# A change to a kernel

A Trainium2 kernel in raw Bass. Each change is traced through the code before it is run; then its result is given, and at the end why.

## The inputs

From the reference program:

~~~python
kernel_name = 'mk_adj_preln_d2_adj_256_422be1'
~~~

The reference program's inputs, by name, type and shape:

~~~text
x: float32 [64, 256, 256]
adj: float32 [64, 256, 256]
L0_gnn_W: float32 [256, 256]
L0_gnn_b: float32 [256]
L1_gnn_w_se: float32 [3, 256]
L1_gnn_b_se: float32 [3]
L1_gnn_conv1_w: float32 [256, 256, 1]
L1_gnn_bn1_g: float32 [256]
L1_gnn_bn1_b: float32 [256]
L1_gnn_bn1_m: float32 [256]
L1_gnn_bn1_v: float32 [256]
L1_gnn_conv2_w: float32 [256, 256, 17]
L1_gnn_bn2_g: float32 [256]
L1_gnn_bn2_b: float32 [256]
L1_gnn_bn2_m: float32 [256]
L1_gnn_bn2_v: float32 [256]
L1_gnn_w_msg: float32 [256, 256]
L1_gnn_b_msg: float32 [256]
L1_gnn_w_ih: float32 [768, 512]
L1_gnn_b_ih: float32 [768]
L1_gnn_w_hh: float32 [768, 256]
L1_gnn_b_hh: float32 [768]
~~~

## The kernel

This version passes the check below. Parts that the changes do not touch are left out, as marked.

~~~python
from contextlib import ExitStack
import numpy as np
import concourse.bass as bass
from concourse import mybir
F32 = mybir.dt.float32
F32R = mybir.dt.float32r
ACT = mybir.ActivationFunctionType
ALU = mybir.AluOpType
AX_X = mybir.AxisListType.X
NT = 32
EPS = 1e-5
TINY = 1e-30
# ... lines 13 to 32 left out
class Queues:
    def __init__(self, nc, ctx):
        self.nc, self.ctx = nc, ctx
        self.q = {e: [] for e in ("sync", "scalar", "vector", "gpsimd", "tensor")}
        self.sems, self.count = {}, {}
        self.seen = {e: {} for e in self.q}
    def wait(self, eng, after):
        for name, v in after:
            if self.seen[eng].get(name, 0) < v:
                self.seen[eng][name] = v
                self.q[eng].append(lambda e, s=self.sems[name], v=v: e.wait_ge(s, v))
    def op(self, eng, name, build, after=(), inc=1):
        self.wait(eng, after)
        if name is None:
            self.q[eng].append(build)
            return None
        if name not in self.sems:
            self.sems[name] = self.ctx.enter_context(self.nc.semaphore(name.replace(".", "_")))
            self.count[name] = 0
        self.count[name] += inc
        self.q[eng].append(lambda e, s=self.sems[name]: build(e).then_inc(s, inc))
        return name, self.count[name]
    def run(self, eng, e):
        for build in self.q[eng]:
            build(e)
def gnn_kernel(nc, x, adj, w0t, w1mt, wset, wgt, w2r, bc, cols, ftab, gtab, eye, out):
    NB = x.shape[0]
    NP, NG = NB // 2, NB // 4
    x_v = x.rearrange("b (t p) c -> b p t c", p=128)
# ... lines 62 to 68 stand in the diff
        Q = Queues(nc, ctx)
        op = Q.op
        def sb(scope, name, shape, dt=F32):
            return scope.enter_context(nc.sbuf_tensor(name, shape, dt))
        P = [ctx.enter_context(nc.psum_tensor(f"P{i}", [128, 512], F32)) for i in range(8)]
        held = [[] for _ in P]
        turn = [0]
        def bank():
            k = turn[0] % 8
            turn[0] += 1
            return k, held[k]
        def mm3(lhs, rhs, o, first, last, pairs):
            steps = [(l, r) for l, r in pairs]
            n = 3 * len(steps)
            i = 0
            for l, r in steps:
                for a, c in ((0, 0), (0, 1), (1, 0)):
                    yield (lhs[a][l], rhs[c][r], o, first and i == 0, last and i == n - 1)
                    i += 1
        def products(name, steps, after):
            Q.wait("tensor", after)
            steps = list(steps)
            for i, (l, r, o, start, stop) in enumerate(steps):
                done = op("tensor", name if i == len(steps) - 1 else None,
                          lambda e, l=l, r=r, o=o, start=start, stop=stop:
                          e.matmul(o, l, r, start=start, stop=stop, skip_group_check=True))
            return done
        def turns(name, steps, after):
            Q.wait("tensor", after)
            for i, (o, a) in enumerate(steps):
                done = op("tensor", name if i == len(steps) - 1 else None,
                          lambda e, o=o, a=a: e.transpose(o, a, ident[:, :]))
            return done
        def act(name, o, i, func, after, bias=0.0, scale=1.0):
            return op("scalar", name, lambda e: e.activation(o, i, func, bias=bias, scale=scale), after)
        def copy(name, o, i, after):
            return op("scalar", name, lambda e: e.copy(o, i), after)
        def tt(name, o, a, b, alu, after, eng="vector"):
            return op(eng, name, lambda e: e.tensor_tensor(o, a, b, alu), after)
        def ts(name, o, a, s1, s2, op0, op1, after, eng="vector"):
            if op1 is None:
                return op(eng, name, lambda e: e.tensor_scalar(o, a, s1, None, op0), after)
            return op(eng, name, lambda e: e.tensor_scalar(o, a, s1, s2, op0, op1), after)
        def stt(name, o, a, s, b, op0, op1, after):
            return op("vector", name, lambda e: e.scalar_tensor_tensor(
                out=o, in0=a, scalar=s, in1=b, op0=op0, op1=op1), after)
# ... lines 115 to 125 stand in the diff
        wse = [sb(p1, f"wse{h}", [128, 2, 128], F32R) for h in "hl"]
        b0 = sb(p1, "b0", [128, 256])
# ... lines 128 to 193 stand in the diff
                odd[j] = eo1[:, :] if j == 1 else r2[:, 9 - j, :]
# ... lines 195 to 201 stand in the diff
                    if f < lo_f:
                        continue
                    parts = []
                    for par in range(2):
                        terms = [(src[j], float(fun(2 * np.pi * f * j / NT)))
                                 for j in range(9) if j % 2 == par and j in src]
                        if f in (0, 8):
                            terms = [(s, round(c)) for s, c in terms]
                        terms = [(s, float(c)) for s, c in terms if c != 0.0]
                        parts.append(terms)
                    both = f not in (8,)
                    if fun is np.cos:
# ... lines 214 to 216 left out
                    if not both:
                        dst = [wf2[:, lo_slot, :]]
                        terms = parts[0] + parts[1]
                        t = ts("f.t", dst[0], terms[0][0], terms[0][1], None, ALU.mult, None, [t])
                        yield
                        for s, c in terms[1:]:
                            t = stt("f.t", dst[0], s, c, dst[0], ALU.mult, ALU.add, [t])
                            yield
                        continue
                    for par in range(2):
                        d = tab[par][:, :]
                        s, c = parts[par][0] if parts[par] else (None, None)
                        t = ts("f.t", d, s, c, None, ALU.mult, None, [t])
                        yield
                        for s, c in parts[par][1:]:
                            t = stt("f.t", d, s, c, d, ALU.mult, ALU.add, [t])
                            yield
                    t1 = tt("f.t", wf2[:, lo_slot, :], tab[0][:, :], tab[1][:, :], ALU.add, [t])
                    yield
                    if fun is np.cos:
                        t = tt("f.t", wf2[:, hi_slot, :], tab[0][:, :], tab[1][:, :], ALU.subtract, [t1])
                    else:
# ... lines 239 to 259 stand in the diff
        ax = [[sb(p1, f"ax{h}{i}", [128, 512], F32R) for h in "hl"] for i in range(1)]
        nm = [[sb(p1, f"nm{h}{i}", [128, 512], F32R) for h in "hl"] for i in range(1)]
        sm = [sb(p1, f"sm{i}", [128, 64]) for i in range(2)]
# ... lines 263 to 298 stand in the diff
            T["hdhi", b] = copy("hdhi", hdx[z][0][:, :, :], hd[:, :, :], tk(("hd", b), ("agg", b - 2)))
            T["hdlo", b] = tt("hdlo", hdx[z][1][:, :, :], hd[:, :, :], hdx[z][0][:, :, :], ALU.subtract,
                              tk(("hdhi", b), ("agg", b - 2)), eng="gpsimd")
        def halves(tag, b, pair, k, after, wait):
            T[tag + "hi", b] = copy(tag + "hi", pair[0], P[k][:, :], [after] + wait)
            T[tag + "lo", b] = tt(tag + "lo", pair[1], P[k][:, :], pair[0], ALU.subtract,
# ... lines 305 to 328 stand in the diff
        def out0(b):
            s, z, smt = b % 3, b % 2, sm[b % 2]
            k, free = bank()
            steps = []
            for n in range(2):
                steps += mm3([{f: h[:, f * 256 + n * 128:f * 256 + n * 128 + 128] for f in range(2)} for h in ag[0]],
# ... lines 335 to 352 stand in the diff
        def xn_turn(b):
            z = b % 2
            k, free = bank()
            t = T["xnt", b] = turns("xnt", [(P[k][:, c * 256 + i * 128:c * 256 + i * 128 + 128],
                                             xn[:, i, c * 128:c * 128 + 128])
                                            for c in range(2) for i in range(2)], free + tk(("xn", b)))
            T["xt", b] = copy("xt", xt[z][:, :], P[k][:, :], [t] + tk(("sxt", b - 2), ("xxlo", b - 2)))
# ... lines 360 to 397 stand in the diff
            steps = [(uu[z][0:96, m * 128:m * 128 + 128], vv[z][0:96, :], P[k][:, m * 256:m * 256 + 256], True, True)
                     for m in range(2)]
# ... lines 400 to 406 stand in the diff
        def nmp(b):
            z = b % 2
# ... lines 409 to 453 stand in the diff
        wg = [sb(ctx, f"wg{h}", [128, 6, 768], F32R) for h in "hl"]
        ft = [sb(ctx, f"ft{h}", [128, 320], F32R) for h in "hl"]
        gt = sb(ctx, "gt", [128, 64])
        xf = sb(ctx, "xf", [128, 2, 16, 3, 4, 16])
        stage = ExitStack()
        st_wg = sb(stage, "st_wg", [128, 4, 768])
# ... lines 460 to 467 stand in the diff
        nmx = [sb(ctx, f"nmx{h}", [128, 2, 512], F32R) for h in "hl"]
        xct = sb(ctx, "xct", [128, 2, 256])
        xcx = [sb(ctx, f"xcx{h}", [128, 2, 2, 256], F32R) for h in "hl"]
        tr = sb(ctx, "tr", [128, 512])
        tz = sb(ctx, "tz", [128, 512])
        gn = sb(ctx, "gn", [128, 512])
        nn = sb(ctx, "nn", [128, 512])
        oo = sb(ctx, "oo", [128, 2, 2, 256])
        x2l = [sb(ctx, f"x2l{i}", [128, 512]) for i in range(1)]
        osb = [sb(ctx, f"osb{i}", [128, 512]) for i in range(1)]
        t_f = load("ld.ft", st_ft[:, :], ftab)
        t_g = load("ld.gt", gt[:, :], gtab)
        _, t_ft = split("ft", ft[0][:, :], ft[1][:, :], st_ft[:, :], [t_f])
        def gru_weights():
            for c in range(6):
                t = load(f"ld.wg{c % 4}", st_wg[:, c % 4, :], wgt.rearrange("(k p) n -> k p n", p=128)[c],
# ... lines 484 to 492 stand in the diff
            for h in range(2):
                T[f"lnm{h}", p] = load(f"ld.nm{h}", nmx[h][:, :, :].bitcast(F32),
# ... lines 495 to 511 stand in the diff
                held[k] = tk(("xf", b))
                T["xfn", b] = ts("xfn", xf[:, c, :, 0, j, :], xf[:, c, :, 2, j, :], -1.0, None, ALU.mult, None,
                                 wait + tk(("xf", b)))
        def freq(g, u):
            f4, o = u // 2, u % 2
            k, free = bank()
            steps = []
            for i in range(4):
                f = 4 * f4 + i
                mov = [xf[:, c, f, :, :, :].rearrange("p q b t -> p (q b t)") for c in range(2)]
                w = lambda slot, c: wf[:, slot, c, o * 128:o * 128 + 128]
                r = P[k][:, i * 128:i * 128 + 128]
                if f == 0:
                    steps += [(w(0, c), mov[c][:, 64:128], r[:, 0:64], c == 0, c == 1) for c in range(2)]
                    steps += [(w(16, c), mov[c][:, 128:192], r[:, 64:128], c == 0, c == 1) for c in range(2)]
                else:
                    for c in range(2):
                        steps += [(w(f, c), mov[c][:, 64:192], r, c == 0, False),
                                  (w(16 + f, c), mov[c][:, 0:128], r, False, c == 1)]
            t = T["frq", g] = products("frq", steps, free + [t_wf] + tk(*[("xf", 4 * g + j) for j in range(4)],
# ... lines 532 to 534 left out
            wait = [t] + tk(("ytt", 4 * g - 1))
            if u % 2:
                T["yfv", g] = op("vector", "yfv", lambda e: e.tensor_copy(dst, src), wait)
                held[k] = [T["yfv", g]]
            else:
                T["yfa", g] = copy("yfa", dst, src, wait)
                held[k] = [T["yfa", g]]
        def idft(b):
            g, j, p, i = b // 4, b % 4, b // 2, b % 2
            toks = []
            for a in range(2):
                k, free = bank()
                steps = []
                for q in range(2):
                    for o in range(2):
                        w = 16 * j + 8 * a + 4 * q
                        src = yf[:, o, w:w + 4, :, :].rearrange("p t q f -> p (t q f)")
                        steps.append((P[k][:, q * 256 + o * 128:q * 256 + o * 128 + 128], src))
                t = T["ytt", b] = turns("ytt", steps, free + tk(("yfa", g), ("yfv", g)))
                dst = yt[0][:, 2 * a:2 * a + 2, :].rearrange("p q o -> p (q o)")
                wait = [t] + tk(("idf", b - 1))
                if a:
                    t = op("vector", "yt1", lambda e, dst=dst, k=k: e.tensor_copy(dst, P[k][:, :]), wait)
                else:
                    t = copy("yt0", dst, P[k][:, :], wait)
                held[k] = [t]
                toks.append(t)
            T["yt", b] = toks
        def idft2(b):
            g, j, p, i = b // 4, b % 4, b // 2, b % 2
            k, free = bank()
            steps = [(yt[0][:, q, o * 128:o * 128 + 128], gt[:, :],
# ... lines 567 to 569 left out
            for o in range(2):
                t2 = stt("xct", xct[:, o, :], P[k][:, o * 256:o * 256 + 256], b2[:, o:o + 1],
# ... lines 572 to 582 left out
        def gru(p):
# ... lines 584 to 587 left out
            for o in range(2):
                def gate(name, n, blocks, after):
                    k, free = bank()
# ... lines 591 to 597 left out
                t_g2 = act("gn", gn[:, :], P[kh][:, :], ACT.Identity, [th] + tk(("nn", p, 1 - o)), scale=0.5,
                           bias=hn_b[:, o:o + 1])
                held[kh] = [t_g2]
                kr, t = gate("g.r", 0, [4, 5, 2, 3, 0, 1], of_xn + of_nm + of_xc)
                t_r = act("tr", tr[:, :], P[kr][:, :], ACT.Tanh, [t] + tk(("e", p, 1 - o)), scale=0.5,
                          bias=hrz[:, o:o + 1])
# ... lines 604 to 608 left out
                t_n = T["nn", p, o] = act("nn", nn[:, :], gn[:, :], ACT.Tanh, [t] + tk(("oo", p, 1 - o)),
                                          bias=n_b[:, o:o + 1])
                kz, t = gate("g.z", 1, [4, 5, 2, 3, 0, 1], [])
                T["gru", p] = t
                t_z = act("tz", tz[:, :], P[kz][:, :], ACT.Tanh, [t] + tk(("oo", p, 1 - o)), scale=0.5,
                          bias=hrz[:, 2 + o:3 + o])
# ... lines 615 to 623 left out
        def out1(b):
            p, i = b // 2, b % 2
            T["lx2", b] = load("ld.x2", x2l[0][:, :], x2_d[b], tk(("osb", b - 1)))
            k, free = bank()
            steps = [(P[k][:, t * 256 + o * 128:t * 256 + o * 128 + 128], oo[:, o, i, t * 128:t * 128 + 128])
                     for t in range(2) for o in range(2)]
            t = T["ot", b] = turns("ot", steps, free + tk(("oo", p, 0), ("oo", p, 1)))
            T["osb", b] = tt("osb", osb[0][:, :], P[k][:, :], x2l[0][:, :], ALU.add, [t] + tk(("lx2", b), ("so", b - 1)))
            held[k] = [T["osb", b]]
            T["so", b] = load("st.out", out_v[b], osb[0][:, :].rearrange("p (t c) -> p t c", t=2), tk(("osb", b)))
# ... lines 634 to 637 left out
        for b in range(4):
            dft(b)
            if b + 2 < NB:
# ... lines 641 to 643 left out
        for g in range(NG):
            more = g + 1 < NG
            load_pair(2 * g + 1)
            for u in range(8):
                freq(g, u)
                if g and u in (2, 4):
                    out1(4 * g - 2 + (u - 2) // 2)
            split_xn(2 * g)
            for h in range(2):
# ... lines 653 to 663 stand in the diff
                        out1(4 * g + 1)
                    idft2(b)
                gru(p)
                if p + 1 < NP:
                    load_nm(p + 1)
                if h == 0:
                    split_xn(p + 1)
                    if p + 2 < NP:
                        load_pair(p + 2)
        out1(NB - 2)
        out1(NB - 1)
        Q.wait("sync", [(n, v) for n, v in Q.count.items() if n.startswith("st.")])
        block = ctx.enter_context(nc.Block())
        @block.sync
        def _(e):
            Q.run("sync", e)
        @block.scalar
        def _(e):
            Q.run("scalar", e)
        @block.vector
        def _(e):
            Q.run("vector", e)
        @block.gpsimd
        def _(e):
            Q.run("gpsimd", e)
        @block.tensor
        def _(e):
            Q.run("tensor", e)
def kernel(**inputs):
    import concourse.bacc as bacc
    from concourse.bass_utils import run_bass_kernel_spmd
    a = {k: np.asarray(v) for k, v in inputs.items()}
    rows = lambda v: np.broadcast_to(v[None, :], (128, 256))
    wse = np.zeros((256, 128), np.float32)
    bse = np.zeros((128, 1), np.float32)
    for base in (0, 32, 64):
        wse[:, base:base + 3] = a["L1_gnn_w_se"].T
        bse[base:base + 3, 0] = a["L1_gnn_b_se"]
    by_part = lambda v: v.reshape(-1, 128).T
    arrays = {
        "x": a["x"],
        "adj": a["adj"],
        "w0t": a["L0_gnn_W"].T,
# ... lines 707 to 719 stand in the diff
    }
    arrays = {f"in_{k}": np.ascontiguousarray(v) for k, v in arrays.items()}
    nc = bacc.Bacc("TRN2", target_bir_lowering=False, num_devices=1)
    args = [nc.dram_tensor(n, v.shape, mybir.dt.from_np(v.dtype), kind="ExternalInput").ap()
            for n, v in arrays.items()]
    out = nc.dram_tensor("out", a["x"].shape, F32, kind="ExternalOutput").ap()
    gnn_kernel(nc, *args, out)
    r = run_bass_kernel_spmd(nc, [arrays], core_ids=[0])
    return r.results[0]["out"]
~~~

## The check

Each version is built for the chip and then run in the instruction-level simulator with its race detector on. The run must end, and the outputs must be finite and agree with the reference within bounds. A version can fail by a data race, a semaphore race, a deadlock, NaN or inf, wrong values, a read of memory that it has not written, or a refusal by the build. The simulator fills memory that was never written with NaN and refuses most reads of bytes that still belong to an earlier tile.

## Change 1, to the kernel above

~~~diff
--- before.py
+++ after.py
@@ -62,7 +62,7 @@
     adj_v = adj.rearrange("b (t p) m -> b p t m", p=128)
     out_v = out.rearrange("b (t p) c -> b p t c", p=128)
     x2_d = nc.dram_tensor("x2_d", (NB, 128, 512), F32, kind="Internal").ap()
-    h1_d = nc.dram_tensor("h1_d", (NB, 128, 512), F32, kind="Internal").ap()
+    h1_d = nc.dram_tensor("h1_d", (NB, 2, 128, 2, 256), F32, kind="Internal").ap()
     xn_d = nc.dram_tensor("xn_d", (NP, 128, 2, 2, 256), F32, kind="Internal").ap()
     nm_d = nc.dram_tensor("nm_d", (NP, 2, 128, 2, 2, 256), F32, kind="Internal").ap()
     with ExitStack() as ctx:
@@ -115,11 +115,11 @@
         def load(name, o, i, after=()):
             return op("sync", name, lambda e: e.dma_start(o, i), after, inc=16)
         ident = sb(ctx, "ident", [128, 128])
-        col = sb(ctx, "col", [128, 24])
+        col = sb(ctx, "col", [128, 32])
         cold = sb(ctx, "cold", [128, 24])
         wf = sb(ctx, "wf", [128, 32, 2, 256])
         t_ident = load("ld.ident", ident[:, :], eye[:, 0:128])
-        t_col = load("ld.col", col[:, 0:21], cols)
+        t_col = load("ld.col", col[:, 0:29], cols)
         p1 = ExitStack()
         w0 = [sb(p1, f"w0{h}", [128, 2, 256], F32R) for h in "hl"]
         w1m = [sb(p1, f"w1m{h}", [128, 2, 512], F32R) for h in "hl"]
@@ -128,66 +128,82 @@
         b1m = sb(p1, "b1m", [128, 512])
         s2 = sb(p1, "s2", [128, 256])
         eye2 = sb(p1, "eye2", [128, 512])
+        half = sb(p1, "half", [128, 4])
+        xs = [sb(p1, f"xs{i}", [128, 2, 256]) for i in range(3)]
+        as_ = [sb(p1, f"as{i}", [128, 2, 256]) for i in range(2)]
+        T = {}
+        def tk(*keys):
+            return [T[k] for k in keys if k in T and T[k] is not None]
+        def loads(b):
+            T["x", b] = load(f"ld.x{b % 3}", xs[b % 3][:, :, :], x_v[b], tk(("x2", b - 3)))
+            T["a", b] = load(f"ld.a{b % 2}", as_[b % 2][:, :, :], adj_v[b], tk(("ajt", b - 2), ("deg", b - 2)))
+        loads(0)
         t_eye2 = load("ld.eye2", eye2[:, :], eye)
-        half4 = sb(p1, "half4", [128, 4])
-        eo1 = sb(p1, "eo1", [128, 512])
-        tab = [sb(p1, f"tab{i}", [128, 512]) for i in range(2)]
         stage = ExitStack()
         st_w0 = sb(stage, "st_w0", [128, 2, 256])
         st_w1 = sb(stage, "st_w1", [128, 2, 512])
         st_se = sb(stage, "st_se", [128, 2, 128])
-        half = sb(stage, "half", [128, 256])
-        st_bc = sb(stage, "st_bc", [128, 8, 256])
-        tl_bc = load("ld.bc", st_bc[:, :, :], bc)
+        ones = sb(stage, "ones", [128, 128])
+        diag = sb(stage, "diag", [128, 6, 128])
+        s1r = sb(stage, "s1r", [128, 256])
         tl_w0 = load("ld.w0", st_w0[:, :, :], w0t.rearrange("(k p) n -> p k n", p=128))
         tl_w1 = load("ld.w1", st_w1[:, :, :], w1mt.rearrange("(k p) n -> p k n", p=128))
         tl_se = load("ld.se", st_se[:, :, :], wset.rearrange("(k p) n -> p k n", p=128))
+        t_b0 = load("ld.b0", b0[:, :], bc[:, 0, :])
+        t_bm = load("ld.bm", b1m[:, 256:512], bc[:, 1, :])
+        loads(1)
         def rsqrt(name, o, a, after):
-            h = half4 if a.shape[-1] <= 4 else half
-            return tt(name, o, a, h[:, 0:a.shape[-1]], ALU.pow, [t_half] + after, eng="gpsimd")
+            return tt(name, o, a, half[:, 0:a.shape[-1]], ALU.pow, [t_half] + after, eng="gpsimd")
         def split(tag, hi, lo, full, after):
             th = copy(f"{tag}.hi", hi, full, after)
             tl = tt(f"{tag}.lo", lo, full, hi, ALU.subtract, [th])
             return th, tl
-        L0B, G1, B1, M1, V1, G2, V2, MB = range(8)
+        t_half = op("gpsimd", "half", lambda e: e.memset(half[:, :], -0.5))
+        t_one = op("gpsimd", "one", lambda e: e.memset(ones[:, :], 1.0))
+        t = ts("c.v", cold[:, 20:24], col[:, 12:16], EPS, None, ALU.add, None, [t_col])
+        t = rsqrt("c.rs", cold[:, 0:4], cold[:, 20:24], [t])
+        t = tt("c.s", cold[:, 0:4], cold[:, 0:4], col[:, 0:4], ALU.mult, [t])
+        t = tt("c.m", cold[:, 4:8], cold[:, 0:4], col[:, 8:12], ALU.mult, [t])
+        t_b2 = tt("c.b", cold[:, 4:8], col[:, 4:8], cold[:, 4:8], ALU.subtract, [t])
+        t = tt("c.rz", cold[:, 8:12], col[:, 16:20], col[:, 22:26], ALU.add, [t_col])
+        t = ts("c.hrz", cold[:, 8:12], cold[:, 8:12], 0.5, None, ALU.mult, None, [t])
+        t = ts("c.hn", cold[:, 12:14], col[:, 26:28], 0.5, None, ALU.mult, None, [t_col])
+        t_cold = ts("c.se2", cold[:, 14:15], col[:, 28:29], 2.0, None, ALU.mult, None, [t_col])
+        bse, bse2 = col[:, 28:29], cold[:, 14:15]
+        for i in range(6):
+            t = ts("diag", diag[:, i, :], ident[:, :], cold[:, i:i + 1], None, ALU.mult, None, [t_b2, t_ident])
+        k, free = bank()
+        t = products("rows", [(ones[:, :], diag[:, i, :], P[k][:, i * 128:i * 128 + 128], True, True)
+                              for i in range(4)], free + [t, t_one])
+        t_s1 = copy("s1r", s1r[:, :], P[k][:, 0:256], [t])
+        t_s2 = copy("s2", s2[:, :], P[k][:, 256:512], [t])
+        held[k] = [t_s2]
+        k, free = bank()
+        t = products("rows", [(ones[:, :], diag[:, 4 + i, :], P[k][:, i * 128:i * 128 + 128], True, True)
+                              for i in range(2)], free)
+        t_rows = t
+        t_b1m = copy("b1r", b1m[:, 0:256], P[k][:, 0:256], [t])
+        held[k] = [t_b1m]
         _, t_w0 = split("w0", w0[0][:, :, :], w0[1][:, :, :], st_w0[:, :, :], [tl_w0])
         _, t_wse = split("wse", wse[0][:, :, :], wse[1][:, :, :], st_se[:, :, :], [tl_se])
-        t_b0 = ts("b0", b0[:, :], st_bc[:, L0B, :], 0.0, None, ALU.add, None, [tl_bc])
-        op("gpsimd", None, lambda e: e.memset(half4[:, :], -0.5))
-        t_half = op("gpsimd", "half", lambda e: e.memset(half[:, :], -0.5))
-        t = ts("bn1.v", st_bc[:, V1, :], st_bc[:, V1, :], EPS, None, ALU.add, None, [tl_bc])
-        t = rsqrt("bn1.rs", st_bc[:, V1, :], st_bc[:, V1, :], [t])
-        t_s1 = tt("bn1.s", st_bc[:, V1, :], st_bc[:, V1, :], st_bc[:, G1, :], ALU.mult, [t])
-        t = tt("bn1.m", st_bc[:, M1, :], st_bc[:, M1, :], st_bc[:, V1, :], ALU.mult, [t_s1])
-        t = tt("bn1.b", b1m[:, 0:256], st_bc[:, B1, :], st_bc[:, M1, :], ALU.subtract, [t])
-        t_b1m = ts("bmsg", b1m[:, 256:512], st_bc[:, MB, :], 0.0, None, ALU.add, None, [tl_bc])
-        t = ts("bn2.v", s2[:, :], st_bc[:, V2, :], EPS, None, ALU.add, None, [tl_bc])
-        t = rsqrt("bn2.rs", s2[:, :], s2[:, :], [t])
-        t_s2 = tt("bn2.s", s2[:, :], s2[:, :], st_bc[:, G2, :], ALU.mult, [t])
         for k in range(2):
-            t = tt("w1.s", st_w1[:, k, 0:256], st_w1[:, k, 0:256], st_bc[:, V1, :], ALU.mult, [t_s1, tl_w1])
+            t = tt("w1.s", st_w1[:, k, 0:256], st_w1[:, k, 0:256], s1r[:, :], ALU.mult, [t_s1, tl_w1])
         _, t_w1m = split("w1m", w1m[0][:, :, :], w1m[1][:, :, :], st_w1[:, :, :], [t])
-        t = ts("c.v", cold[:, 0:2], col[:, 6:8], EPS, None, ALU.add, None, [t_col])
-        t = rsqrt("c.rs", cold[:, 0:2], cold[:, 0:2], [t])
-        t = tt("c.s", cold[:, 2:4], cold[:, 0:2], col[:, 0:2], ALU.mult, [t])
-        t = tt("c.m", cold[:, 4:6], cold[:, 2:4], col[:, 4:6], ALU.mult, [t])
-        t_b2 = tt("c.b", cold[:, 6:8], col[:, 2:4], cold[:, 4:6], ALU.subtract, [t])
-        t = tt("c.rz", cold[:, 8:12], col[:, 8:12], col[:, 14:18], ALU.add, [t_col])
-        t = ts("c.hrz", cold[:, 12:16], cold[:, 8:12], 0.5, None, ALU.mult, None, [t])
-        t = ts("c.hn", cold[:, 16:18], col[:, 18:20], 0.5, None, ALU.mult, None, [t_col])
-        t_cold = ts("c.se2", cold[:, 18:19], col[:, 20:21], 2.0, None, ALU.mult, None, [t_col])
-        bse, bse2 = col[:, 20:21], cold[:, 18:19]
-        stage_done = [t_w0, t_wse, t_b0, t_b1m, t_s2, t_w1m]
+        stage_done = [t_w0, t_wse, t_rows, t_w1m]
         stage.close()
-        raw = sb(p1, "raw", [128, 17, 2, 256])
-        t_raw = load("ld.raw", raw[:, :, :, :], w2r, stage_done)
-        r2 = raw[:, :, :, :].rearrange("p k c o -> p k (c o)")
-        wf2 = wf[:, :, :, :].rearrange("p f c o -> p f (c o)")
+        raw = sb(p1, "raw", [128, 17, 256])
+        eo1 = sb(p1, "eo1", [128, 256])
+        tab = [sb(p1, f"tab{i}", [128, 256]) for i in range(2)]
         def freq_weights():
             t = None
+            for cb in range(2):
+                yield from freq_half(cb, stage_done if cb == 0 else [("f.t", Q.count["f.t"])])
+        def freq_half(cb, after):
+            t_raw = load("ld.raw", raw[:, :, :], w2r[cb], after)
+            r2, wf2 = raw, wf[:, :, cb, :]
             for k in range(17):
-                for c in range(2):
-                    t = tt("f.w", raw[:, k, c, :], raw[:, k, c, :], s2[:, :], ALU.mult, [t_raw, t_s2])
+                t = tt("f.w", raw[:, k, :], raw[:, k, :], s2[:, :], ALU.mult, [t_raw, t_s2])
+                if k % 2:
                     yield
             even, odd = {0: r2[:, 8, :]}, {}
             for j in range(1, 9):
@@ -195,7 +211,6 @@
                 t1 = tt("f.o", odd[j], r2[:, 8 + j, :], r2[:, 8 - j, :], ALU.subtract, [t])
                 t = tt("f.e", r2[:, 8 + j, :], r2[:, 8 + j, :], r2[:, 8 - j, :], ALU.add, [t1])
                 even[j] = r2[:, 8 + j, :]
-                yield
                 yield
             for f in range(9):
                 for fun, src, lo_f in ((np.cos, even, 0), (np.sin, odd, 1)):
@@ -239,21 +254,18 @@
                         t = tt("f.t", wf2[:, hi_slot, :], tab[1][:, :], tab[0][:, :], ALU.subtract, [t1])
                     yield
         weights = freq_weights()
-        xs = [sb(p1, f"xs{i}", [128, 2, 256]) for i in range(3)]
-        as_ = [sb(p1, f"as{i}", [128, 2, 256]) for i in range(2)]
         hd = sb(p1, "hd", [128, 2, 256])
         hdx = [[sb(p1, f"hd{h}{i}", [128, 2, 256], F32R) for h in "hl"] for i in range(2)]
-        at = [sb(p1, f"at{i}", [128, 512]) for i in range(3)]
+        at = [sb(p1, f"at{i}", [128, 512]) for i in range(4)]
         ah = sb(p1, "ah", [128, 512])
-        aj = [[sb(p1, f"aj{h}{i}", [128, 512], F32R) for h in "hl"] for i in range(1)]
+        aj = [[sb(p1, f"aj{h}{i}", [128, 512], F32R) for h in "hl"] for i in range(2)]
         ag = [[sb(p1, f"ag{h}{i}", [128, 512], F32R) for h in "hl"] for i in range(1)]
         x2 = [sb(p1, f"x2{i}", [128, 2, 256]) for i in range(2)]
         xn = sb(p1, "xn", [128, 2, 256])
         xt = [sb(p1, f"xt{i}", [128, 512]) for i in range(2)]
         xx = [[sb(p1, f"xx{h}{i}", [128, 512], F32R) for h in "hl"] for i in range(2)]
         tcm = sb(p1, "tcm", [128, 2, 512])
-        h1 = [sb(p1, f"h1{i}", [128, 2, 256]) for i in range(1)]
-        ms = [[sb(p1, f"ms{h}{i}", [128, 2, 256], F32R) for h in "hl"] for i in range(2)]
+        cm = [[sb(p1, f"cm{h}{i}", [128, 2, 512], F32R) for h in "hl"] for i in range(2)]
         uu = [sb(p1, f"uu{i}", [128, 256]) for i in range(2)]
         vv = [sb(p1, f"vv{i}", [128, 256]) for i in range(2)]
         af = sb(p1, "af", [128, 512])
@@ -263,36 +275,27 @@
         for i in range(2):
             op("vector", None, lambda e, i=i: e.memset(uu[i][32:64, :], -1.0))
             t_ones = op("vector", "ones", lambda e, i=i: e.memset(vv[i][64:96, :], -1.0))
-        T = {}
-        def tk(*keys):
-            return [T[k] for k in keys if k in T and T[k] is not None]
-        def loads(b):
-            s = b % 3
-            T["x", b] = load(f"ld.x{s}", xs[s][:, :, :], x_v[b], tk(("x2", b - 3)))
-            T["a", b] = load(f"ld.a{b % 2}", as_[b % 2][:, :, :], adj_v[b], tk(("ajt", b - 2), ("deg", b - 2)))
         def norm(tag, b, src, base, after, smt):
             st = smt[:, base:base + 12].rearrange("p (t s) -> p t s", t=2)
             mv = smt[:, base + 12:base + 16].rearrange("p (t s) -> p t s", t=2)
             for i in range(2):
                 t = op("vector", f"{tag}.st", lambda e, i=i: e.bn_stats(st[:, i, :], src[:, i, :]), after)
             for i in range(2):
-                t2 = op("vector", f"{tag}.ag", lambda e, i=i: e.bn_aggr(mv[:, i, :], st[:, i, :]), [t])
-            t3 = ts(f"{tag}.v", smt[:, base + 16:base + 18], mv[:, :, 1], EPS, None, ALU.add, None, [t2])
-            return mv[:, :, 0], t3
+                t = op("vector", f"{tag}.ag", lambda e, i=i: e.bn_aggr(mv[:, i, :], st[:, i, :]), [t])
+            ts(f"{tag}.m", smt[:, base + 16:base + 18], mv[:, :, 0], -1.0, None, ALU.mult, None, [t])
+            return ts(f"{tag}.v", smt[:, base + 18:base + 20], mv[:, :, 1], EPS, None, ALU.add, None, [t])
         def prep(b):
             s, z, smt = b % 3, b % 2, sm[b % 2]
-            mean, t_v = norm("n0", b, xs[s], 0, tk(("x", b), ("hd", b - 2), ("xn", b - 2), ("u", b - 2)), smt)
-            deg, dd = smt[:, 18:20], smt[:, 22:24]
-            rs, dp = smt[:, 28:30], smt[:, 30:32]
-            sd, sbias = smt[:, 24:26], smt[:, 26:28]
-            t = op("vector", "deg", lambda e: e.tensor_reduce(smt[:, 20:22], as_[b % 2][:, :, :], AX_X, ALU.add),
-                   tk(("a", b)))
-            T["deg", b] = t
-            t_d = ts("degm", deg, smt[:, 20:22], 1.0, TINY, ALU.add, ALU.max, [t])
-            t = rsqrt("rs0", smt[:, 28:32], smt[:, 16:20], [t_v, t_d])
-            t = stt("dd", dd, smt[:, 20:22], -1.0, dp, ALU.is_gt, ALU.mult, [t])
-            t = tt("sd", sd, rs, dd, ALU.mult, [t])
-            t = stt("sbias", sbias, mean, -1.0, sd, ALU.mult, ALU.mult, [t])
+            t_v = norm("n0", b, xs[s], 0, tk(("x", b), ("hd", b - 2), ("u", b - 2)), smt)
+            t = T["deg", b] = op("vector", "deg", lambda e: e.tensor_reduce(
+                smt[:, 22:24], as_[b % 2][:, :, :], AX_X, ALU.add), tk(("a", b)))
+            ts("degp", smt[:, 24:26], smt[:, 22:24], -1.0, None, ALU.is_gt, None, [t])
+            t = ts("degm", smt[:, 20:22], smt[:, 22:24], 1.0, TINY, ALU.add, ALU.max, [t])
+            dd, sd, sbias = smt[:, 30:32], smt[:, 32:34], smt[:, 34:36]
+            t = rsqrt("rs0", smt[:, 26:30], smt[:, 18:22], [t_v, t])
+            t = T["dd", b] = tt("dd", dd, smt[:, 28:30], smt[:, 24:26], ALU.mult, [t], eng="gpsimd")
+            t = tt("sd", sd, smt[:, 26:28], dd, ALU.mult, [t], eng="gpsimd")
+            t = tt("sbias", sbias, smt[:, 16:18], sd, ALU.mult, [t], eng="gpsimd")
             for i in range(2):
                 T["hd", b] = act("hd", hd[:, i, :], xs[s][:, i, :], ACT.Relu, [t] + tk(("hdlo", b - 1)),
                                  bias=sbias[:, i:i + 1], scale=sd[:, i:i + 1])
@@ -305,24 +308,24 @@
                                   tk((tag + "hi", b)) + wait)
             held[k] = [T[tag + "lo", b]]
         def adj_turn(b):
-            s = b % 3
+            z, s = b % 2, b % 4
             k, free = bank()
             T["ajt", b] = turns("ajt", [(P[k][:, m * 256 + n * 128:m * 256 + n * 128 + 128],
-                                         as_[b % 2][:, n, m * 128:m * 128 + 128])
+                                         as_[z][:, n, m * 128:m * 128 + 128])
                                         for m in range(2) for n in range(2)], free + tk(("a", b)) + [t_ident])
-            T["raw", b] = copy("raw", at[s][:, :], P[k][:, :], tk(("ajt", b), ("am", b - 3)))
+            T["raw", b] = copy("raw", at[s][:, :], P[k][:, :], tk(("ajt", b), ("am", b - 4)))
             T["ah", b] = tt("ah", ah[:, :], P[k][:, :], eye2[:, :], ALU.add, tk(("raw", b), ("ajlo", b - 1)) + [t_eye2])
             held[k] = tk(("ah", b))
-            T["ajhi", b] = copy("ajhi", aj[0][0][:, :], ah[:, :], tk(("ah", b), ("agg", b - 1)))
-            T["ajlo", b] = tt("ajlo", aj[0][1][:, :], ah[:, :], aj[0][0][:, :], ALU.subtract,
-                              tk(("ajhi", b), ("agg", b - 1)))
+            T["ajhi", b] = copy("ajhi", aj[z][0][:, :], ah[:, :], tk(("ah", b), ("agg", b - 2)))
+            T["ajlo", b] = tt("ajlo", aj[z][1][:, :], ah[:, :], aj[z][0][:, :], ALU.subtract,
+                              tk(("ajhi", b), ("agg", b - 2)), eng="gpsimd")
         def agg(b):
             z = b % 2
             k, free = bank()
             steps = []
             for f in range(2):
                 steps += mm3([{m: h[:, m, f * 128:f * 128 + 128] for m in range(2)} for h in hdx[z]],
-                             [{m: h[:, m * 256:m * 256 + 256] for m in range(2)} for h in aj[0]],
+                             [{m: h[:, m * 256:m * 256 + 256] for m in range(2)} for h in aj[z]],
                              P[k][:, f * 256:f * 256 + 256], True, True, [(0, 0), (1, 1)])
             T["agg", b] = products("agg", steps, free + tk(("hdlo", b), ("hdhi", b), ("ajlo", b)))
             halves("ag", b, [h[:, :] for h in ag[0]], k, T["agg", b], tk(("out0", b - 1)))
@@ -335,18 +338,18 @@
                              [{f: h[:, f, :] for f in range(2)} for h in w0],
                              P[k][:, n * 256:n * 256 + 256], True, True, [(0, 0), (1, 1)])
             t_o = T["out0", b] = products("out0", steps, free + tk(("aglo", b)) + [t_w0])
-            dd = smt[:, 22:24]
+            dd = smt[:, 30:32]
             for n in range(2):
                 t = stt("u", x2[z][:, n, :], P[k][:, n * 256:n * 256 + 256], dd[:, n:n + 1], b0[:, :],
-                        ALU.mult, ALU.add, [t_o, t_b0] + tk(("sx2", b - 2), ("xn", b - 2)))
+                        ALU.mult, ALU.add, [t_o, t_b0] + tk(("dd", b), ("sx2", b - 2), ("xn", b - 2)))
             T["u", b] = t
             held[k] = [t]
             T["x2", b] = stt("x2", x2[z][:, :, :], x2[z][:, :, :], 0.0, xs[s][:, :, :], ALU.max, ALU.add, [t])
             T["sx2", b] = load(f"st.x2{z}", x2_d[b], x2[z][:, :, :].rearrange("p t c -> p (t c)"), tk(("x2", b)))
-            mean, t_v = norm("n1", b, x2[z], 32, tk(("x2", b)), smt)
-            rs, bias = smt[:, 52:54], smt[:, 50:52]
-            t = rsqrt("rs1", rs, smt[:, 48:50], [t_v])
-            t = stt("n1.b", bias, mean, -1.0, rs, ALU.mult, ALU.mult, [t])
+            t = norm("n1", b, x2[z], 40, tk(("x2", b), ("xn", b - 2)), smt)
+            rs, bias = smt[:, 36:38], smt[:, 38:40]
+            t = rsqrt("rs1", rs, smt[:, 58:60], [t])
+            t = tt("n1.b", bias, smt[:, 56:58], rs, ALU.mult, [t], eng="gpsimd")
             for i in range(2):
                 T["xn", b] = act("xn", xn[:, i, :], x2[z][:, i, :], ACT.Relu, [t] + tk(("xnt", b - 1)),
                                  bias=bias[:, i:i + 1], scale=rs[:, i:i + 1])
@@ -360,38 +363,38 @@
             held[k] = [T["xt", b]]
             T["xxhi", b] = copy("xxhi", xx[z][0][:, :], xt[z][:, :], tk(("xt", b), ("cm", b - 2), ("s", b - 2)))
             T["xxlo", b] = tt("xxlo", xx[z][1][:, :], xt[z][:, :], xx[z][0][:, :], ALU.subtract,
-                              tk(("xxhi", b), ("cm", b - 2), ("s", b - 2)))
+                              tk(("xxhi", b), ("cm", b - 2), ("s", b - 2)), eng="gpsimd")
             T["sxt", b] = load(f"st.xt{z}", xn_d[b // 2][:, :, b % 2, :],
                                xt[z][:, :].rearrange("p (c t) -> p c t", c=2), tk(("xt", b)))
         def conv1_msg(b):
             z = b % 2
-            for i in range(2):
-                k, free = bank()
-                steps = mm3([{c: h[:, c * 256 + i * 128:c * 256 + i * 128 + 128] for c in range(2)} for h in xx[z]],
-                            [{c: h[:, c, :] for c in range(2)} for h in w1m],
-                            P[k][:, :], True, True, [(0, 0), (1, 1)])
-                T["cm", b] = products("cm", steps, free + tk(("xxlo", b)) + [t_w1m])
-                t = tt("tcm", tcm[:, i, :], P[k][:, :], b1m[:, :], ALU.add,
-                       tk(("cm", b), ("h1", b - 1), ("mslo", b - 1)) + [t_b1m])
-                held[k] = [t]
-            T["tcm", b] = t
             k, free = bank()
             steps = mm3([{c: h[:, c, :] for c in range(2)} for h in wse],
                         [{c: h[:, c * 256:c * 256 + 256] for c in range(2)} for h in xx[z]],
                         P[k][:, 0:256], True, True, [(0, 0), (1, 1)])
-            t = T["s", b] = products("s", steps, free + [t_wse])
+            t = T["s", b] = products("s", steps, free + tk(("xxlo", b)) + [t_wse])
             wait = [t, t_col, t_cold, t_ones] + tk(("dist", b - 2))
             act(None, vv[z][0:32, :], P[k][0:32, 0:256], ACT.Identity, wait, bias=bse[0:32, :])
             act(None, uu[z][0:32, :], P[k][0:32, 0:256], ACT.Identity, wait, bias=bse2[0:32, :], scale=2.0)
             act(None, vv[z][32:64, :], P[k][32:64, 0:256], ACT.Square, wait, bias=bse[32:64, :])
             T["uv", b] = act("uv", uu[z][64:96, :], P[k][64:96, 0:256], ACT.Square, wait, bias=bse[64:96, :])
             held[k] = [T["uv", b]]
-            T["mshi", b] = act("mshi", ms[z][0][:, :, :], tcm[:, :, 256:512], ACT.Relu,
-                               tk(("tcm", b), ("nmp", b - 2)))
-            T["mslo", b] = stt("mslo", ms[z][1][:, :, :], tcm[:, :, 256:512], 0.0, ms[z][0][:, :, :],
-                               ALU.max, ALU.subtract, tk(("mshi", b), ("nmp", b - 2)))
-            T["h1", b] = act("h1", h1[0][:, :, :], tcm[:, :, 0:256], ACT.Relu, tk(("tcm", b), ("sh1", b - 1)))
-            T["sh1", b] = load("st.h1", h1_d[b], h1[0][:, :, :].rearrange("p t c -> p (t c)"), tk(("h1", b)))
+            for i in range(2):
+                k, free = bank()
+                steps = mm3([{c: h[:, c * 256 + i * 128:c * 256 + i * 128 + 128] for c in range(2)} for h in xx[z]],
+                            [{c: h[:, c, :] for c in range(2)} for h in w1m],
+                            P[k][:, :], True, True, [(0, 0), (1, 1)])
+                T["cm", b] = products("cm", steps, free + [t_w1m])
+                t = tt("tcm", tcm[:, i, :], P[k][:, :], b1m[:, :], ALU.add,
+                       tk(("cm", b), ("cmlo", b - 1)) + [t_b1m, t_bm])
+                held[k] = [t]
+            wait = tk(("nmp", b - 2), ("sh10", b - 2), ("sh11", b - 2))
+            T["cmhi", b] = act("cmhi", cm[z][0][:, :, :], tcm[:, :, :], ACT.Relu, [t] + wait)
+            T["cmlo", b] = stt("cmlo", cm[z][1][:, :, :], tcm[:, :, :], 0.0, cm[z][0][:, :, :],
+                               ALU.max, ALU.subtract, tk(("cmhi", b)) + wait)
+            for h in range(2):
+                T[f"sh1{h}", b] = load(f"st.h1{h}{z}", h1_d[b, h], cm[z][h][:, :, 0:256].bitcast(F32),
+                                       tk(("cmlo", b) if h else ("cmhi", b)))
         def dist(b):
             z = b % 2
             k, free = bank()
@@ -400,7 +403,7 @@
             t = T["dist", b] = products("dist", steps, free + tk(("uv", b)))
             T["af", b] = act("af", af[:, :], P[k][:, :], ACT.Exp, [t] + tk(("axlo", b - 1)))
             held[k] = [T["af", b]]
-            T["am", b] = tt("am", af[:, :], af[:, :], at[b % 3][:, :], ALU.mult, tk(("af", b), ("raw", b)))
+            T["am", b] = tt("am", af[:, :], af[:, :], at[b % 4][:, :], ALU.mult, tk(("af", b), ("raw", b)))
             T["axhi", b] = copy("axhi", ax[0][0][:, :], af[:, :], tk(("am", b), ("nmp", b - 1)))
             T["axlo", b] = tt("axlo", ax[0][1][:, :], af[:, :], ax[0][0][:, :], ALU.subtract,
                               tk(("axhi", b), ("nmp", b - 1)), eng="gpsimd")
@@ -409,45 +412,44 @@
             k, free = bank()
             steps = []
             for d in range(2):
-                steps += mm3([{m: h[:, m, d * 128:d * 128 + 128] for m in range(2)} for h in ms[z]],
+                steps += mm3([{m: h[:, m, 256 + d * 128:256 + d * 128 + 128] for m in range(2)} for h in cm[z]],
                              [{m: h[:, m * 256:m * 256 + 256] for m in range(2)} for h in ax[0]],
                              P[k][:, d * 256:d * 256 + 256], True, True, [(0, 0), (1, 1)])
-            t = T["nmp", b] = products("nmp", steps, free + tk(("mslo", b), ("axlo", b), ("axhi", b)))
+            t = T["nmp", b] = products("nmp", steps, free + tk(("cmlo", b), ("axlo", b), ("axhi", b)))
             halves("nm", b, [h[:, :] for h in nm[0]], k, t, tk(("snm0", b - 1), ("snm1", b - 1)))
             for h in range(2):
                 T[f"snm{h}", b] = load(f"st.nm{h}", nm_d[b // 2, h][:, :, b % 2, :],
                                        nm[0][h][:, :].bitcast(F32).rearrange("p (c t) -> p c t", c=2),
                                        tk(("nmlo", b) if h else ("nmhi", b)))
-        loads(0)
-        loads(1)
         prep(0)
-        for i in range(NB + 2):
-            if i < NB:
-                adj_turn(i)
-            if i + 2 < NB:
-                loads(i + 2)
-            if 0 <= i - 2:
-                conv1_msg(i - 2)
+        adj_turn(0)
+        loads(2)
+        for i in range(NB + 3):
             if i < NB:
                 agg(i)
-            if 0 <= i - 2:
+            if i + 1 < NB:
+                prep(i + 1)
+            if 0 <= i - 3:
+                nmp(i - 3)
+            if 0 <= i - 2 < NB:
+                conv1_msg(i - 2)
                 dist(i - 2)
             if 0 <= i - 1 < NB:
                 xn_turn(i - 1)
             if i < NB:
                 out0(i)
-                if i + 1 < NB:
-                    prep(i + 1)
-            if 0 <= i - 2:
-                nmp(i - 2)
-            for _ in range(-(-260 // NB)):
+            if i + 1 < NB:
+                adj_turn(i + 1)
+            if i + 3 < NB:
+                loads(i + 3)
+            for _ in range(-(-400 // NB)):
                 next(weights, None)
         for _ in weights:
             pass
         t_wf = ("f.t", Q.count["f.t"])
-        part1 = tk(("nmlo", NB - 1), ("nmp", NB - 1), ("axlo", NB - 1), ("h1", NB - 1), ("mslo", NB - 1)) + [t_wf]
+        part1 = tk(("nmlo", NB - 1), ("nmp", NB - 1), ("axlo", NB - 1), ("cmlo", NB - 1)) + [t_wf]
         for b in (NB - 2, NB - 1):
-            part1 += tk(("sx2", b), ("sxt", b), ("sh1", b), ("snm0", b), ("snm1", b))
+            part1 += tk(("sx2", b), ("sxt", b), ("sh10", b), ("sh11", b), ("snm0", b), ("snm1", b))
         p1.close()
         for e in Q.q:
             Q.wait(e, part1)
@@ -460,8 +462,7 @@
         st_ft = sb(stage, "st_ft", [128, 320])
         stage.close()
         yf = sb(ctx, "yf", [128, 2, 64, 2, 16])
-        h1f = [sb(ctx, f"h1f{i}", [128, 512]) for i in range(2)]
-        h1x = [sb(ctx, f"h1x{h}", [128, 512], F32R) for h in "hl"]
+        h1x = [[sb(ctx, f"h1x{h}{i}", [128, 512], F32R) for h in "hl"] for i in range(2)]
         yt = [sb(ctx, f"yt{i}", [128, 4, 256]) for i in range(1)]
         xnf = [sb(ctx, f"xnf{i}", [128, 2, 2, 256]) for i in range(2)]
         xnx = [sb(ctx, f"xnx{h}", [128, 2, 512], F32R) for h in "hl"]
@@ -484,9 +485,11 @@
                          [T["wg", c - 4]] if c >= 4 else [])
                 th = copy("wg.hi", wg[0][:, c, :], st_wg[:, c % 4, :], [t])
                 T["wg", c] = tt("wg.lo", wg[1][:, c, :], st_wg[:, c % 4, :], wg[0][:, c, :], ALU.subtract, [th])
-        b2, hrz, hn_b, n_b = cold[:, 6:8], cold[:, 12:16], cold[:, 16:18], col[:, 12:14]
+        b2, hrz, hn_b, n_b = cold[:, 6:8], cold[:, 8:12], cold[:, 12:14], col[:, 20:22]
         def load_h1(b):
-            T["lh1", b] = load(f"ld.h1{b % 2}", h1f[b % 2][:, :], h1_d[b], tk(("h1xlo", b - 2)))
+            for h in range(2):
+                T[f"lh1{h}", b] = load(f"ld.h1{h}{b % 2}", h1x[b % 2][h][:, :].bitcast(F32),
+                                       h1_d[b, h].rearrange("p t c -> p (t c)"), tk(("dft", b - 2)))
         def load_pair(p):
             T["lxn", p] = load(f"ld.xn{p % 2}", xnf[p % 2][:, :, :, :], xn_d[p], tk(("dl", p - 2)))
         def load_nm(p):
@@ -495,17 +498,14 @@
                                        nm_d[p, h].rearrange("p c i t -> p c (i t)"), tk(("gru", p - 1)))
         def dft(b):
             j = b % 4
-            T["h1xhi", b] = copy("h1xhi", h1x[0][:, :], h1f[b % 2][:, :], tk(("lh1", b), ("dft", b - 1)))
-            T["h1xlo", b] = tt("h1xlo", h1x[1][:, :], h1f[b % 2][:, :], h1x[0][:, :], ALU.subtract,
-                               tk(("h1xhi", b), ("dft", b - 1)), eng="gpsimd")
             for c in range(2):
                 k, free = bank()
                 steps = []
                 for i in range(2):
-                    steps += mm3([{0: h[:, i * 256 + c * 128:i * 256 + c * 128 + 128]} for h in h1x],
+                    steps += mm3([{0: h[:, i * 256 + c * 128:i * 256 + c * 128 + 128]} for h in h1x[b % 2]],
                                  [{0: f[:, 32:320] if i == 0 else f[:, 0:288]} for f in ft],
                                  P[k][:, 0:288] if i == 0 else P[k][:, 224:512], i == 0, i == 1, [(0, 0)])
-                t = T["dft", b] = products("dft", steps, free + tk(("h1xlo", b), ("h1xhi", b)) + [t_ft])
+                t = T["dft", b] = products("dft", steps, free + tk(("lh10", b), ("lh11", b)) + [t_ft])
                 wait = [t] + tk(("frq", b // 4 - 1))
                 pv = P[k][:, :].rearrange("p (t q f) -> p f q t", t=16, q=2, f=16)
                 T["xf", b] = copy("xf", xf[:, c, :, 1:3, j, :], pv, wait)
@@ -653,11 +653,11 @@
                 p = 2 * g + h
                 for i in range(2):
                     b = 2 * p + i
+                    idft(b)
                     if more:
                         dft(b + 4)
                         if b + 6 < NB:
                             load_h1(b + 6)
-                    idft(b)
                     if h and i == 0:
                         out1(4 * g)
                     if h and i == 1:
@@ -707,13 +707,12 @@
         "w1mt": np.concatenate([a["L1_gnn_conv1_w"][:, :, 0].T, a["L1_gnn_w_msg"].T], axis=1),
         "wset": wse,
         "wgt": np.concatenate([a["L1_gnn_w_ih"].T, a["L1_gnn_w_hh"].T], axis=0),
-        "w2r": a["L1_gnn_conv2_w"].transpose(1, 2, 0).reshape(2, 128, 17, 256).transpose(1, 2, 0, 3),
+        "w2r": a["L1_gnn_conv2_w"].transpose(1, 2, 0).reshape(2, 128, 17, 256),
         "bc": np.stack([rows(a[n]) for n in (
-            "L0_gnn_b", "L1_gnn_bn1_g", "L1_gnn_bn1_b", "L1_gnn_bn1_m", "L1_gnn_bn1_v",
-            "L1_gnn_bn2_g", "L1_gnn_bn2_v", "L1_gnn_b_msg")], axis=1),
+            "L0_gnn_b", "L1_gnn_b_msg")], axis=1),
         "cols": np.concatenate([by_part(a[n]) for n in (
-            "L1_gnn_bn2_g", "L1_gnn_bn2_b", "L1_gnn_bn2_m", "L1_gnn_bn2_v", "L1_gnn_b_ih", "L1_gnn_b_hh")]
-            + [bse], axis=1),
+            "L1_gnn_bn1_g", "L1_gnn_bn2_g", "L1_gnn_bn1_b", "L1_gnn_bn2_b", "L1_gnn_bn1_m", "L1_gnn_bn2_m",
+            "L1_gnn_bn1_v", "L1_gnn_bn2_v", "L1_gnn_b_ih", "L1_gnn_b_hh")] + [bse], axis=1),
         "ftab": dft_table(),
         "gtab": idft_table(),
         "eye": np.eye(256, dtype=np.float32).reshape(2, 128, 256).transpose(1, 0, 2).reshape(128, 512),
~~~

### Trace

1. Hunks in order.
- `h1_d` becomes (NB,2,128,2,256). `col` grows to 32 columns, 29 of them loaded.
- Setup: `half` shrinks to [128,4]; `xs`, `as_`, `T`, `loads` move up; `ones`, `diag`, `s1r` are new. The bn1/bn2 rows come from a ones-times-diagonal matmul in two PSUM banks, semaphore `rows`. `cold` is re-indexed and `bc` shrinks to 2 rows.
- `raw`, `eo1`, `tab` are halved and the frequency weights run twice over `cb`.
- `at` has 4 slots, `aj` 2, `cm` replaces `ms` and `h1`.
- `norm`, `prep`, `out0`: new `sm` columns, small arithmetic moved to gpsimd.
- `adj_turn`, `agg`, `xn_turn`, `conv1_msg`, `dist`, `nmp`: slot indices, `ajlo` and `xxlo` on gpsimd, `s` before `cm`, h1 stored as hi and lo.
- The first-part loop is reordered to NB+3 trips; `part1` is edited.
- Second part: `h1x` double-buffered and loaded directly; `idft(b)` before `dft(b + 4)`; host arrays `w2r`, `bc`, `cols`.

2. Do the columns of `col` match their users? The host order gives bn1_g 0:2, bn2_g 2:4, bn1_b 4:6, bn2_b 6:8, bn1_m 8:10, bn2_m 10:12, bn1_v 12:14, bn2_v 14:16, b_ih 16:22, b_hh 22:28, bse 28:29, in total 29. `c.v` reads 12:16. `c.s` multiplies by 0:4, giving s1 and s2 in cold 0:4. `c.m` uses 8:12 and `c.b` uses 4:8, giving b1 in cold 4:6 and b2 in 6:8. `c.rz` adds 16:20 and 22:26, `c.hn` uses 26:28, `n_b` is 20:22. `b2 = cold[:, 6:8]`, `hrz = cold[:, 8:12]` and `hn_b = cold[:, 12:14]` agree.

3. Row broadcast. `diag[:, i, :]` is ident times cold column i, so `ones.T @ diag` gives `P[:, i*128+n] = cold[n, i]`. Bank 0 holds s1 in 0:256 and s2 in 256:512. Bank 1 holds b1 in 0:256. Each matmul has start and stop on its own columns. The start clears bits over the whole bank, not data (the Trainium skill's PSUM page), and nothing accumulates later there. `products` waits on the last `diag` and on `t_one`. `held[0] = [t_s2]` follows `s1r` on the same ScalarE queue, which that page calls strict FIFO. Values are right.

4. Is stage memory free when `raw` is loaded? Stage bytes: 2048+4096+1024+512+3072+1024 = 11776. `raw` is 17*256*4 = 17408, so on a stack allocator it covers all of them. Its load waits `[t_w0, t_wse, t_rows, t_w1m]`. `t_rows` ends the reads of `ones` and `diag`; `t_w1m` follows the reads of `s1r` and `st_w1`; the others cover `st_w0` and `st_se`. Closed by that wait list.

5. Second trip of `freq_half`: the load waits `("f.t", Q.count["f.t"])`, evaluated after the first half is exhausted. The last VectorE instruction of a half is an `f.t`, after every `f.w`, `f.o` and `f.e`. `eo1` and `tab` are rewritten only after `f.w`, which waits `t_raw`, so they are ordered as well. `w2r[cb]` is [128,17,256], input channels cb*128 on, matching `wf[:, :, cb, :]`. This wait blocks the sync queue, yet the awaited vector work depends only on tokens created earlier. Every wait in this builder names an already enqueued increment, so no cycle forms.

6. Columns of `sm`. n0: stats 0:12, mean/var 12:16, negative mean 16:18, var 18:20, degm 20:22, deg 22:24, mask 24:26, rsqrt 26:30 from 18:22, dd 30:32, sd 32:34, sbias 34:36. n1: rs 36:38, bias 38:40, stats 40:52, 52:56, 56:58, 58:60. No overlap, within 64. `rsqrt` asks for 4 columns of `half`, which has 4. The mask is 1 for deg > -1 and the signs come out: `sbias = -mean*sd`.

7. Reuse of `sm`. `prep(b)` dropped the wait on `xn(b-2)`. Does it write anything that reads? Its columns are 0:36; `xn` reads 36:40. The n1 norm takes `("xn", b - 2)` instead. `dd(b-2)` is read by `u(b-2)`, waited in n0; gpsimd writes `dd` only after `rs0`, which waits vector work behind that wait. `u` now waits `("dd", b)`. The gpsimd chain waits each predecessor. The `.m` result is read by gpsimd after a wait on the later `.v` or `degm` of the same FIFO vector queue. Closed.

8. Loop by hand. i=0: agg(0), prep(1), out0(0), adj_turn(1), loads(3). loads(3) waits x2(0), ajt(1) and deg(1), all enqueued. i=5: agg(5), prep(6), nmp(2), conv1_msg(3), dist(3), xn_turn(4), out0(5), adj_turn(6), loads(8). `at[6%4]` waits am(2), emitted in trip 4; dist(3) reads slot 3. `aj[0]` for 6 waits agg(4). `ah` waits ajlo(5), which waits ajhi(5). `ax` for 3 waits nmp(2), just emitted. `xx[0]` for 4 waits cm(2) and s(2). `ag` for 5 waits out0(4). Last: i=NB+2 runs nmp(NB-1) only.

9. `cm` slots. `cmhi(b)` waits nmp(b-2), sh10(b-2), sh11(b-2); `cmlo` waits the same plus cmhi. `tcm(b)` waits cmlo(b-1), which waits cmhi(b-1), so both readers are done. nmp reads columns 256+d*128, the message half. With `s` moved first, its wait on xxlo(b) sits ahead of the `cm` matmuls on the tensor queue. `t_bm` and `t_b1m` are both in the `tcm` wait.

10. DMA semaphores. `st.h1{h}{z}` has at most one store in flight, because the store for b follows cmhi(b), which waited sh1(b-2). `ld.h1{h}{b%2}` for b waits dft(b-2), which waited both loads of b-2. `ld.raw` is separated by f.t. `part1` waits sh10 and sh11 for NB-2 and NB-1, so both parities finish before `h1_d` is read.

11. Second part. `h1_d[b, h].rearrange("p t c -> p (t c)")` is [128,512], with element t*256+c as `dft` slices it. The store keeps the F32R bits through `.bitcast(F32)`, the same hi/lo split as before. load_h1(b+6) follows dft(b+4). dft(b+4) writes `xf` after frq(g), while idft reads `yf`, so the swap touches no common buffer. The initial `load_h1` calls are in lines left out and the diff does not touch them.

12. Space in the first part, in bytes: before `raw` 66272+30736 = 97008; `raw`, `eo1`, `tab` 20480 → 117488; `hd` to `tcm` 55296 → 172784; `cm` 16384 → 189168; `uu`, `vv`, `af`, `ax`, `nm`, `sm` 14848 → 204016. About 208 KiB = 212992 is usable by the Trainium skill's SBUF page. The old layout was 8192 larger. In the second part 4096+4096 becomes 8192, unchanged.

13. Engine rules. The new gpsimd operands (`ah`, `aj`, `xt`, `xx`, `sm`, `ones`) are all SBUF; the `rows` copies out of PSUM are on ScalarE. Semaphore names moved to gpsimd (`ajlo`, `xxlo`, `n1.b`, `dd`, `sd`, `sbias`) are each incremented by one engine only.

14. No fault was found. The riskiest new access is the second `ld.raw` into a live buffer, closed by `[("f.t", Q.count["f.t"])]`; next is `cm` held by matmul and stores, closed by `wait = tk(("nmp", b - 2), ("sh10", b - 2), ("sh11", b - 2))`. The forecast is a pass.

Verdict before the run: it passes the check (chance of passing: 88 in 100).

### Result

The version passed the check.

## Why change 1 passed

A near version failed with a data race:

~~~text
RaceCondition: Single-core race (core 0)
WRITE(xn) without proper synchronization with prior op READ(xn) which is PE instruction #67, but this WRITE is only synchronized with PE instructions through #62.
Prior Instruction I-14119 :  PE Matmult wait:S[xn]>=2 out=[dt.float32@P1_set:[[512, 128], [1, 128]]] in=[dt.float32@ident_set:[[128, 128], [1, 128]], dt.float32@xn_set:[[512, 128], [1, 128]]] start_tensor_calc=True stop_tensor_calc=True is_transpose=True tile_size=(128, 128) tile_position=(0, 0) 
[cut]
~~~

From that version to this one:

~~~diff
--- before.py
+++ after.py
@@ -435,4 +435,6 @@
                 conv1_msg(i - 2)
                 dist(i - 2)
+            if 0 <= i - 1 < NB:
+                xn_turn(i - 1)
             if i < NB:
                 out0(i)
@@ -441,6 +443,4 @@
             if i + 3 < NB:
                 loads(i + 3)
-            if 0 <= i - 1 < NB:
-                xn_turn(i - 1)
             for _ in range(-(-400 // NB)):
                 next(weights, None)
~~~

The easiest place to break is the single `xn` buffer. In `out0(b)`, the two `act("xn", xn[:, i, :], ...)` calls overwrite it with the wait `tk(("xnt", b - 1))`. `tk` keeps only keys already in `T` ("for k in keys if k in T"), so a token not yet built silently gives no wait. `xn_turn(b)` creates `T["xnt", b]`. The reordered loop still calls `xn_turn(i - 1)` before `out0(i)`, so `out0(i)` finds `("xnt", i - 1)` and ScalarE waits for the last TensorE transpose of the old values.

The near version differs only in placing `xn_turn(i - 1)` after `out0(i)`, `adj_turn(i + 1)` and `loads(i + 3)`. There, at i=1, `out0(1)` is built while `("xnt", 0)` is missing. The message fits: the prior read of `xn` is a PE transpose with `wait:S[xn]>=2`, which is the count after batch 0's two writes. The write of `xn` is synchronized only through PE #62, while the read is #67. The message does not print the write, but a count of the TensorE instructions places it. The near version enqueues 6 for `rows`, 4 for `ajt` of batch 0, 12 for `agg(0)`, 12 for `out0(0)`, 4 for `ajt` of batch 1, 12 for `agg(1)` and 12 for `out0(1)`, which makes 62. After the 4 of `ajt` for batch 2, the first transpose of `xn_turn(0)` is #67. The write that is synchronized through #62 is `out0(1)`'s.

The rule comes from the code: a wait through `tk` exists only if its token was created earlier in build order. The message confirms the missing ordering.

The simulator pass leaves chip behaviour not run.

The trace in hindsight. The forecast was right, but no step decided it on the main risk. Step 8 lists "xn_turn(4), out0(5)" and never tests the wait on `("xnt", 4)`; step 14 ranks `ld.raw` and `cm` as riskiest instead.

Step 8's last trip, "runs nmp(NB-1) only", holds for the batch calls; like its other trips, it leaves out the `next(weights, None)` calls.

False: step 11, "the swap touches no common buffer": `idft` and `dft` each take two banks of `P` through `bank()`, guarded by `held`. Step 12, "8192 larger": 20480 saved, less 2048+4096+6144+32 added, is 8160 before any padding.

The result settles that the layout fits and that the simulator found no race. Step 11 leaves the initial `load_h1` calls to left-out lines.

To carry over. When a build loop is reordered and its helper drops missing tokens as `tk` does, check for each single-buffered tile that the call creating the reader's token still precedes the call that overwrites the tile.
